# A change to a kernel

A Trainium2 kernel in raw Bass. Each change is traced through the code before it is run; then its result is given, and at the end why.

## The inputs

From the reference program:

~~~python
kernel_name = 'mk_seq_preln_d1_jaxref_r8_7ce3b1'
~~~

The reference program's inputs, by name, type and shape:

~~~text
L0_attn_x: float32 [4, 1024, 128]
L0_attn_Wqkv: float32 [128, 384]
L0_attn_Wout: float32 [128, 128]
L0_ffn_group_centroids: float32 [8, 128]
L0_ffn_expert_centroids: float32 [32, 128]
L0_ffn_bias: float32 [32]
L0_ffn_wg: float32 [32, 128, 256]
L0_ffn_wu: float32 [32, 128, 256]
L0_ffn_wd: float32 [32, 256, 128]
L0_ffn_sg: float32 [128, 256]
L0_ffn_su: float32 [128, 256]
L0_ffn_sd: float32 [256, 128]
~~~

## The kernel

This version passes the check below. Parts that the changes do not touch are left out, as marked.

~~~python
from collections import namedtuple
from contextlib import ExitStack
import concourse.bass as bass
from concourse import mybir
F32 = mybir.dt.float32
F32R = mybir.dt.float32r
BF16 = mybir.dt.bfloat16
U32 = mybir.dt.uint32
ALU = mybir.AluOpType
ACT = mybir.ActivationFunctionType
AX = mybir.AxisListType
P = 128
H, DH, WIN = 16, 8, 64
HALF = DH // 2
STRIP = 64
NS = P // STRIP
NG = H // NS
NPART = 6
Q_SLOTS = ((0, 1, 3), (3, 1, 2), (5, 1, 1))
K_SLOTS = ((1, 2, 3), (0, 4, 2), (2, 1, 1))
PEN_ROW = NPART * DH
PW = 2 * P
NX = 4
NU = PW // P * H // 4
NEG = -1e30
NE, NGR, TOPG, TOPK = 32, 8, 4, 4
EPG = NE // NGR
FF = 256
EPS = 1e-5
Tile = namedtuple("Tile", "n half b")
def tile_of(half, b):
    return Tile(2 * half + b, half, b)
def constants(N, T):
    import numpy as np
# ... lines 35 to 45 left out
    fields = {
# ... lines 47 to 53 left out
        "numbers": np.tile(np.arange(NE), (P, 1)),
        "first": np.tile(np.arange(NE) * (cap // P), (P, 1)),
        "limit": np.tile((np.arange(NE) + 1) * cap, (P, 1)),
# ... lines 57 to 60 left out
    at, where = 0, {}
    for name, a in fields.items():
        where[name] = (at, a.shape[1])
        at += a.shape[1]
    return np.concatenate([np.asarray(a, np.float32) for a in fields.values()], 1), where, cap
def block_kernel(nc, x, w_qkv, w_out, group_c, expert_c, bias, w_g, w_u, w_d, s_g, s_u, s_d, const, out, where, cap):
    BT, T, D = x.shape
    N = BT * T
    NT = N // P
    NP = N // PW
    NSLOT = NE * cap
    ST = cap // P
    ROW = D + 2
    OOB = float(1 << 20)
    QK_SCALE = float(DH) ** -0.5
    CH = cap // 2
    TAB = where["cos"][0]
    NM = N // 512
    DRAIN = 4
    EARLY = 6
    NR = 16
    CSTEPS = 2
    GROUPS = ((0, 2), (2, 4), (4, 12), (12, 20), (20, 28), (28, 32))
    def group_of(n):
        return [g for g, (first, last) in enumerate(GROUPS) if first <= 2 * n < last][0]
    NB = 3
    NZERO = 8
    FILL_ROWS = (0, 64, 112, P)
    NFILL = 4
    assert all(n * ST >= PW * k for k, n in enumerate(FILL_ROWS[:3])) and cap <= 3 * PW
    assert D == P and cap % P == 0 and NT % 2 == 0 and H * DH == D and T % PW == 0 and T // PW == NX
    x_v = x.rearrange("b (t p) d -> p (b t) d", p=P)
    out_v = out.rearrange("b (t p) d -> p (b t) d", p=P)
    slots_d = nc.dram_tensor("expert_slots", [NSLOT, ROW], F32, kind="Internal").ap()
    pairs_d = nc.dram_tensor("pair_results", [N * TOPK, D], F32, kind="Internal").ap()
    q_d = nc.dram_tensor("rotated_queries", [NP, NPART, DH, NS, NG * PW], BF16, kind="Internal").ap()
    k_d = nc.dram_tensor("rotated_keys", [NP, NPART, DH, NS, NG * (WIN + PW)], BF16, kind="Internal").ap()
    slots_v = slots_d.rearrange("(e p j) c -> e p (j c)", p=P, j=ST)
    pairs_v = pairs_d.rearrange("(p t k) d -> t p (k d)", p=P, k=TOPK)
    with ExitStack() as ctx:
        def sb(name, shape, dt=F32, stack=None):
            return (stack or ctx).enter_context(nc.sbuf_tensor(name, shape, dt))
        def sem(name):
            return ctx.enter_context(nc.semaphore(name))
        bank_pairs = [ctx.enter_context(nc.psum_tensor(f"banks{i}", [P, 2, 512], F32)) for i in range(4)]
        bank = [bank_pairs[i // 2][:, i % 2] for i in range(8)]
# ... lines 107 to 110 left out
        def field(name):
            at, n = where[name]
            return cst[:, at:at + n]
        ident = field("ident")
        numbers = field("numbers")
# ... lines 116 to 184 left out
        wgu = sb("wgu", [P, 2, 2, FF])
        wdn = sb("wdn", [P, 2, 2, D])
        fill = sb("fill", [P, ST, ROW])
        zero = sb("zero", [P, TOPK * D])
        xg = sb("xg", [P, 2, ST, ROW])
        ypair = sb("ypair", [P, 2, ST, 2])
        yidx = sb("yidx", [P, 2, ST], U32)
        with ExitStack() as attention_only:
            qS = sb("qS", [P, NX, NG, PW], BF16, attention_only)
# ... lines 194 to 197 left out
        xgT_parts = sb("xgT_parts", [P, 2, 2, cap], F32R)
        hact = sb("hact", [P, 2, 2, cap])
        sact = sb("sact", [P, 2, 2, 512])
        yout = sb("yout", [P, 2, ST, D])
        rload = sb("rload", [P, NR, TOPK, D])
        results = [rload[:, 2 * c:2 * c + 2] for c in range(NR // 2)]
# ... lines 204 to 209 left out
        pos_read slots slot_ready sh_gu sh_act sh_mul sh_down sh_added
        xgT_done xgT_hi xgT_lo wgu_hi wgu_lo gu_done h_act h_mul down_done y_evac ypair_ready yidx_ready half_sum comb_step stored""".split()
        S = namedtuple("Semaphores", names)(*[sem(n) for n in names])
        strips = [sem(f"strips{b}") for b in range(NX)]
        filled = [sem(f"filled{b}") for b in range(len(FILL_ROWS) - 1)]
        dispatched = [sem(f"dispatched{b}") for b in range(NB)]
        wgu_arrived = [sem(f"wgu_arrived{b}") for b in range(2)]
        wdn_arrived = [sem(f"wdn_arrived{b}") for b in range(2)]
        xg_arrived = [sem(f"xg_arrived{b}") for b in range(2)]
        y_sent = [sem(f"y_sent{b}") for b in range(2)]
        r_arrived = [sem(f"r_arrived{b}") for b in range(NR // 2)]
        def wait(eng, s, value):
            if not (isinstance(value, int) and value < 1):
                eng.wait_ge(s, value)
        def hold(eng):
            eng.nop(nofuse=True)
        def attention_steps(step):
            for tau in range(-1, NP + 6):
                step(*[tau - k if 0 <= tau - k < NP else None for k in (-1, 0, 2, 3, 4, 5, 6)])
        def lagged_steps(eng, step, count, ahead):
            FIRST = 3
            LAST = FIRST + (count - 1 - FIRST) // 2 * 2
            lags = range(-1 if ahead else 0, 2)
            def straight(n):
                step(*[tile_of((n - k) // 2, (n - k) % 2) if 0 <= n - k < count else None for k in lags])
            for n in range(-1 if ahead else 0, FIRST):
                straight(n)
            with eng.Fori(0, (LAST - FIRST) // 2) as i:
                for c in range(2):
                    step(*[tile_of(i + (FIRST + c - k) // 2, (FIRST + c - k) % 2) for k in lags])
            for n in range(LAST, count + 1):
                straight(n)
        block = ctx.enter_context(nc.Block())
        @block.sync
        def _(sp):
# ... lines 245 to 251 left out
            def load_wgu(e, c):
                sp.dma_start(wgu[:, c, 0], w_g[e]).then_inc(wgu_arrived[c], 16)
                sp.dma_start(wgu[:, c, 1], w_u[e]).then_inc(wgu_arrived[c], 16)
            def load_wdn(e, c):
                sp.dma_start(wdn[:, c], w_d[e].rearrange("(h p) n -> p h n", p=P)).then_inc(wdn_arrived[c], 16)
            def load_slots(e, c):
                sp.dma_start(xg[:, c].rearrange("p j c -> p (j c)"), slots_v[e]).then_inc(xg_arrived[c], 16)
            def zero_pairs():
                per = NT // NZERO
                for i in range(NZERO):
                    sp.dma_start(pairs_d.rearrange("(p t k) d -> p t (k d)", p=P, k=TOPK)[:, i * per:(i + 1) * per],
                                 zero[:, :].unsqueeze(1).broadcast_to([P, per, TOPK * D])).then_inc(S.zeroed, 16)
            def fill_slots(part, first, last):
                per = NE // NFILL
                lo, hi = FILL_ROWS[part:part + 2]
                for i in range(first, last):
                    sp.dma_start(slots_v[i * per:(i + 1) * per, lo:hi].rearrange("e p c -> p e c"),
                                 fill[lo:hi, :, :].rearrange("p j c -> p (j c)").unsqueeze(1)
                                 .broadcast_to([hi - lo, per, ST * ROW])).then_inc(filled[part], 16)
            def write_part(m, a):
                for w, (to, (first, step, count), lead) in enumerate(((q_d, Q_SLOTS[a], WIN), (k_d, K_SLOTS[a], 0))):
                    if w and a == 0:
                        sp.wait_ge(S.key_lead, m + 1)
                    rows = to[m, first:first + step * (count - 1) + 1:step].rearrange("n d s (g t) -> (d s g) n t", g=NG)
                    sp.dma_start(rows, parts[:, m % 2, a, w, lead:].unsqueeze(1)
                                 .broadcast_to([P, count, WIN + PW - lead])).then_inc(S.qk_written, 16)
# ... lines 278 to 307 left out
            zero_pairs()
            for b in range(NB):
                sp.wait_ge(dispatched[b], 16 * 2 * TOPK * len(range(b, NP, NB)))
            for e in range(2):
                load_slots(e, e)
            def reload(e, c):
                sp.wait_ge(S.xgT_done, 2 * (e - 1))
                sp.wait_ge(S.ypair_ready, e - 1)
                load_slots(e, c)
                sp.wait_ge(S.wgu_lo, e - 1)
                load_wgu(e, c)
            def reload_down(e, c):
                sp.wait_ge(S.down_done, e - 1)
                load_wdn(e, c)
            reload(2, 0)
            with sp.Fori(0, (NE - 4) // 2) as i:
                for k in (3, 4):
                    reload(2 * i + k, k % 2)
                    reload_down(2 * i + (k - 1), (k - 1) % 2)
            reload(NE - 1, 1)
            reload_down(NE - 2, 0)
            reload_down(NE - 1, 1)
            for b in range(2):
                sp.wait_ge(y_sent[b], 16 * ST * (NE // 2))
            sp.wait_ge(S.zeroed, 16 * NZERO)
            pairs_in = pairs_d.rearrange("(p t k) d -> p t (k d)", p=P, k=TOPK)
            def load_results(q):
                c = q % (NR // 2)
                sp.dma_start(results[c].rearrange("p t k d -> p (t k d)"),
                             pairs_in[:, 2 * q:2 * q + 2, :].rearrange("p t c -> p (t c)")).then_inc(r_arrived[c], 16)
# ... lines 338 to 343 left out
        def _(pool):
# ... lines 345 to 353 left out
            def first_power(group):
                first, last = GROUPS[group]
                pool.wait_ge(S.ve1_ready, group + 1)
                pool.wait_ge(S.cent_len, 1)
                g.tensor_tensor(pn[:, first:last], ve1[:, first:last], mhalf[:, 0:last - first], ALU.pow).then_inc(S.n_pow, 1)
            first_power(0)
            first_power(1)
# ... lines 361 to 370 left out
            def step(n, f, p, s, w, r, z):
                y = z - 1 if z is not None and 0 < z and z - 1 + 4 < NP else None
                def dispatch(m, j, k):
                    g.indirect_dma_start(
                        out=slots_d, out_offset=bass.IndirectOffsetOnAxis(ap=sidx[:, m % NB, j, k:k + 1], axis=0),
                        in_=xfe[:, m % NB, j, k, :], in_offset=None, bounds_check=NSLOT - 1,
                        oob_is_err=False).then_inc(dispatched[m % NB], 16)
                def paced(maxima_done):
                    if p is not None:
                        pool.wait_ge(S.p1_reduced, NU * p + maxima_done)
                        hold(pool)
# ... lines 382 to 385 left out
                def marked():
                    pool.wait_ge(S.route, 16 * r + 16)
                    wait(pool, S.pos_done, r)
                    if r == 0:
                        pool.wait_ge(S.casts, 6)
                    g.tensor_tensor(oh2[:, :, :, :], oh[:, :, 0:2], oh[:, :, 2:TOPK], ALU.add).then_inc(S.marks_added, 1)
                    pool.wait_ge(S.marks_added, 2 * r + 1)
                    m = marks[:, r % 2]
                    g.tensor_tensor(m[:, 1:3], oh2[:, :, 0], oh2[:, :, 1], ALU.add).then_inc(S.sel_ready, 1)
                    pool.wait_ge(S.sel_ready, r + 1)
                    wait(pool, S.acc_ready, r)
                    g.tensor_tensor(sum2[:, :], m[:, 1], m[:, 2], ALU.add).then_inc(S.marks_added, 1)
                    pool.wait_ge(S.marks_added, 2 * r + 2)
                    g.tensor_tensor(marks[:, 1 - r % 2, 0], m[:, 0], sum2[:, :], ALU.add).then_inc(S.acc_ready, 1)
                if y is not None:
                    paced(2)
                    dispatch(y, 1, 0)
                    if z is not None:
                        pool.wait_ge(S.pos_read, z + 1)
                        hold(pool)
                    dispatch(y, 1, 1)
                    paced(4)
                    dispatch(y, 1, 2)
                    if f is not None:
                        pool.wait_ge(S.rope_sum, f + 1)
                        hold(pool)
                    dispatch(y, 1, 3)
                if z is not None:
# ... lines 414 to 418 left out
                    pool.wait_ge(S.slot_ready, z + 1)
                    hold(pool)
                    paced(6)
                    dispatch(z, 0, 0)
                    if w is not None:
                        pool.wait_ge(S.ln2, 6 * w + 4)
                        hold(pool)
                    dispatch(z, 0, 1)
                    if n is not None:
                        pool.wait_ge(S.xn_ready, 2 * n + 2)
                        hold(pool)
                    dispatch(z, 0, 2)
                    paced(8)
# ... lines 432 to 434 left out
                            dispatch(z, 1, k)
                if w is not None:
                    pool.wait_ge(S.ln2, 6 * w + 6)
                    if w == 0:
                        pool.wait_ge(S.powers_set, 3)
                    wait(pool, S.xf_ready, 2 * (w - 1))
                    wait(pool, S.unit_ready, w - 1)
                    g.tensor_tensor(pout[:, w % 2], pin[:, :, :], powers[:, :, :], ALU.pow).then_inc(S.w_pow, 1)
                if r is not None:
                    marked()
            attention_steps(step)
            pool.wait_ge(S.zeroed, 16 * NZERO)
            def scatter(e, c, more):
                pool.wait_ge(S.yidx_ready, e + 1)
                for j in range(ST):
                    if j == 3 and more:
                        pool.wait_ge(S.h_mul, 4 * e + 8)
                    pool.wait_ge(S.y_evac, ST * e + (j + 1))
                    hold(pool)
                    g.indirect_dma_start(
                        out=pairs_d, out_offset=bass.IndirectOffsetOnAxis(ap=yidx[:, c, j:j + 1], axis=0),
                        in_=yout[:, c, j, :], in_offset=None, bounds_check=N * TOPK - 1,
                        oob_is_err=False).then_inc(y_sent[c], 16)
            with pool.Fori(0, NE // 2 - 1) as i:
                for c in range(2):
                    scatter(2 * i + c, c, True)
            scatter(NE - 2, 0, True)
            scatter(NE - 1, 1, False)
        @block.scalar
        def _(act):
            a = nc.scalar
            act.dma_start(wqkv[:, :], w_qkv).then_inc(S.wqkv_loaded, 16)
            act.dma_start(cent[0:NGR, :], group_c).then_inc(S.cent_loaded, 16)
            act.dma_start(cent[NGR:NGR + NE, :], expert_c).then_inc(S.cent_loaded, 16)
            act.dma_start(wout[:, :], w_out).then_inc(S.attn_w_loaded, 16)
            act.dma_start(bias_b[:, :], bias.rearrange("(o e) -> o e", o=1).broadcast_to([P, NE]))\
               .then_inc(S.attn_w_loaded, 16)
            act.wait_ge(S.cent_loaded, 32)
            a.activation(cent_sq[:, :], cent[:, :], ACT.Square, accum_out=cent_n[:, 0:1]).then_inc(S.cent_sum, 1)
            act.wait_ge(S.const_loaded, 16)
            a.copy(vals[:, :, :, :, :, :].rearrange("p x j b h c -> p (x j b h c)"),
                   field("zero").broadcast_to([P, 2 * 2 * 2 * H * 32])).then_inc(S.vals_zero, 1)
            def shared_silu(m):
                for h in range(2):
                    act.wait_ge(S.sh_gu, 4 * m + (2 * h + 1))
                    wait(act, S.sh_down, m - 1)
                    a.activation(sact[:, m % 2, h], bank[h][:, :], ACT.Silu).then_inc(S.sh_act, 1)
            def step(n, f, p, s, w, r, z):
                def exponentials(j, c):
                    if s is not None:
                        wait(act, S.pv_done, 2 * (s - 1) + (j + 1))
                        for st in range(NS):
                            u = 4 * j + NS * c + st
                            act.wait_ge(S.p2_scores, NU * s + (u + 1))
                            a.activation(pt[:, u], bank[2 + st][:, :], ACT.Exp, scale=QK_SCALE).then_inc(S.exp_done, 1)
                def values_out(m, j):
                    if m is not None:
                        act.wait_ge(S.pv_done, 2 * m + (j + 1))
                        wait(act, S.pvT_done, 2 * m - 1 + j)
                        a.copy(pvT[:, j], bank[6][:, :]).then_inc(S.pv_evac, 1)
                def middle():
                    if f is not None:
                        act.wait_ge(S.split_rest, f + 1)
                        a.copy(parts[:, f % 2, 1, :, WIN:], r1[:, :, :]).then_inc(S.split_mid, 1)
# ... lines 499 to 502 left out
                if n is not None:
                    act.wait_ge(S.off1_ready, group_of(n) + 1)
                    wait(act, S.xnT_done, n)
                    for t in (2 * n, 2 * n + 1):
                        a.activation(xn[:, t % 2], x_all[:, t, :], ACT.Identity, bias=off1[:, t:t + 1], scale=pn[:, t:t + 1])\
                         .then_inc(S.xn_ready, 1)
                exponentials(0, 0)
                if r is not None:
                    act.wait_ge(S.off2_ready, r + 1)
                    wait(act, dispatched[r % NB], 16 * 2 * TOPK * (r // NB))
                    for j in range(2):
                        a.activation(xfe[:, r % NB, j, :, 0:D], x_all[:, 2 * r + j:2 * r + j + 1, :].broadcast_to([P, TOPK, D]),
                                     ACT.Identity, bias=off2[:, j:j + 1], scale=pout[:, r % 2, 0, j:j + 1])\
                         .then_inc(S.xf_ready, 1)
                if z is not None:
# ... lines 518 to 575 left out
                    act.wait_ge(S.mT_done, p + 1)
                    wait(act, S.p2_scores, NU * p)
                    a.copy(mT[:, :], bank[7][:, :].bitcast(BF16)[:, 0:PW]).then_inc(S.mT_evac, 1)
            attention_steps(step)
            for m in range(DRAIN, EARLY):
                shared_silu(m)
            def expert_step(en, e, ed):
                def silu(ch):
                    for h in range(2):
                        act.wait_ge(S.gu_done, 8 * e.n + (4 * ch + 2 * h + 1))
                        a.activation(hact[:, e.b, h, ch * CH:(ch + 1) * CH], bank[2 + h][:, 0:CH], ACT.Silu)\
                         .then_inc(S.h_act, 1)
                if en is not None:
                    act.wait_ge(wgu_arrived[en.b], 32 * (en.half + 1))
                    wait(act, S.gu_done, 8 * (en.n - 1))
                    a.copy(wgu_parts[:, en.b, 0], wgu[:, en.b]).then_inc(S.wgu_hi, 1)
                if e is not None:
                    wait(act, S.down_done, e.n - 1)
                    silu(0)
                if ed is not None:
                    act.wait_ge(S.down_done, ed.n + 1)
                    wait(act, y_sent[ed.b], 16 * ST * ed.half)
                    act.wait_ge(S.ypair_ready, ed.n + 1)
                    hold(act)
                    for j in range(ST):
                        a.activation(yout[:, ed.b, j], bank[6 + j // 4][:, j % 4 * D:(j % 4 + 1) * D], ACT.Copy,
                                     scale=ypair[:, ed.b, j, 1:2]).then_inc(S.y_evac, 1)
                if e is not None:
                    silu(1)
            lagged_steps(act, expert_step, NE, True)
            for m in range(EARLY, NM):
                shared_silu(m)
            with act.Fori(0, NT // 2) as i:
                act.wait_ge(S.comb_step, CSTEPS * (i + 1))
                act.dma_start(out_v[:, bass.ds(2 * i, 2), :], x_all[:, bass.ds(2 * i, 2), :]).then_inc(S.stored, 16)
            act.wait_ge(S.stored, 16 * NT // 2)
        @block.tensor
        def _(pe):
            mm = nc.tensor.matmul
            pe.wait_ge(S.const_loaded, 16)
            pe.wait_ge(S.wqkv_loaded, 16)
            def shared_gate_up(m):
# ... lines 618 to 622 left out
                for h in range(2):
                    cols = slice(h * P, (h + 1) * P)
                    wait(pe, S.sh_act, 2 * m + (h - 1) if m else 0)
                    mm(bank[h][:, :], sgw[:, cols], xfT_all[:, m * 512:(m + 1) * 512], start=True, stop=True).then_inc(S.sh_gu, 1)
                    wait(pe, S.sh_mul, 2 * m + (h - 1) if m else 0)
                    mm(bank[2 + h][:, :], suw[:, cols], xfT_all[:, m * 512:(m + 1) * 512], start=True, stop=True)\
                      .then_inc(S.sh_gu, 1)
            def shared_down(m):
                pe.wait_ge(S.sh_mul, 2 * m + 2)
                if m == 0:
                    pe.wait_ge(S.onorm, NP)
                if m == 1:
                    pe.wait_ge(S.x1_ready, NP)
                wait(pe, S.sh_added, m - 1)
                for j in range(4):
                    for h in range(2):
                        last = mm(bank[6 + m % 2][:, j * D:(j + 1) * D], sact[:, m % 2, h, j * P:(j + 1) * P], sdw[:, h, :],
                                  start=(h == 0), stop=(h == 1))
                last.then_inc(S.sh_down, 1)
            def step(n, f, p, s, w, r, z):
                def first_scores(j, c):
# ... lines 644 to 652 left out
                    for st in range(NS):
                        rows = slice(STRIP * st, STRIP * (st + 1))
                        for hb in range(2):
                            mm(bank[st][hb * WIN:(hb + 1) * WIN, :].rearrange("p (c j) -> p c j", c=4),
                               ident_b[rows, rows], maskq_b[rows, :].unsqueeze(1).broadcast_to([STRIP, 4, P]),
                               start=True, stop=False, skip_group_check=True)
# ... lines 659 to 716 left out
                def norm_turned():
                    pe.wait_ge(S.xn_ready, 2 * f + 2)
                    if z is not None:
                        pe.wait_ge(S.sc_ready, z + 1)
                    wait(pe, S.rope_s, f)
                    for j in range(2):
                        last = nc.tensor.transpose(bank[5][:, j * P:(j + 1) * P], xn[:, j], ident)
                    last.then_inc(S.xnT_done, 1)
                def projection_swapped():
                    pe.wait_ge(S.xnT_evac, f + 1)
                    if f == 0:
                        pe.wait_ge(S.swapped, 6)
                    for c in range(2):
                        last = mm(bank[5][:, c * PW:(c + 1) * PW], wsw[:, c], xT_all[:, WIN + f * PW:WIN + (f + 1) * PW],
                                  start=True, stop=True)
                    last.then_inc(S.proj_done, 1)
# ... lines 733 to 820 left out
                if p is not None:
# ... lines 822 to 826 left out
                    for j in range(2):
                        at = WIN + p * PW + j * P
                        last = mm(bank[4][:, j * D:(j + 1) * D], xT_all[:, at:at + P], wqkv[:, 2 * D:3 * D],
                                  start=True, stop=True)
                    last.then_inc(S.v_done, 1)
                if p is not None:
                    first_scores(1, 1)
                if r is not None:
                    pe.wait_ge(S.xfT_evac, r + 1)
                    for j in range(2):
                        at = PW + j * (NGR + NE)
                        last = mm(bank[5][:, at:at + NGR + NE], xfT_all[:, r * PW + j * P:r * PW + (j + 1) * P],
                                  centT[:, :], start=True, stop=True)
                    last.then_inc(S.router_done, 1)
                if w == NP - 1:
# ... lines 842 to 867 left out
            def expert_step(en, e, ed):
                def gate_up(ch):
                    for h in range(2):
                        for w in range(2):
                            wait(pe, (S.h_act, S.h_mul)[w],
                                 4 * e.n + (2 * ch + h - 1) if not isinstance(e.n, int) or e.n else 2 * ch + h - 1)
                            for wp, xp in ((0, 0), (0, 1), (1, 0)):
                                last = mm(bank[2 + 2 * w + h][:, 0:CH],
                                          wgu_parts[:, e.b, wp, w, h * P:(h + 1) * P],
                                          xgT_parts[:, e.b, xp, ch * CH:(ch + 1) * CH],
                                          start=(wp + xp == 0), stop=(wp == 1))
                            last.then_inc(S.gu_done, 1)
                if en is not None:
                    pe.wait_ge(xg_arrived[en.b], 16 * (en.half + 1))
                    wait(pe, S.xgT_lo, 2 * en.n)
                    for j in range(ST):
                        tt = nc.tensor.transpose(bank[j // 4][:, j % 4 * P:(j % 4 + 1) * P], xg[:, en.b, j, 0:D],
                                                 ident[:, :])
                        if j == 3 or j == ST - 1:
                            tt.then_inc(S.xgT_done, 1)
                if e is not None:
                    pe.wait_ge(S.wgu_hi, e.n + 1)
                    pe.wait_ge(S.wgu_lo, e.n + 1)
                    pe.wait_ge(S.xgT_lo, 2 * e.n + 2)
                    gate_up(0)
                if ed is not None:
                    pe.wait_ge(wdn_arrived[ed.b], 16 * (ed.half + 1))
                    pe.wait_ge(S.h_mul, 4 * ed.n + 4)
                    wait(pe, S.y_evac, ST * ed.n)
                    for j in range(ST):
                        for h in range(2):
                            last = mm(bank[6 + j // 4][:, j % 4 * D:(j % 4 + 1) * D],
                                      hact[:, ed.b, h, j * P:(j + 1) * P], wdn[:, ed.b, h, :],
                                      start=(h == 0), stop=(h == 1))
                    last.then_inc(S.down_done, 1)
                if e is not None:
                    gate_up(1)
            lagged_steps(pe, expert_step, NE, True)
            pe.wait_ge(S.h_act, 4 * NE)
            pe.wait_ge(S.h_mul, 4 * NE)
            pe.wait_ge(S.y_evac, ST * NE)
            for m in range(EARLY, NM):
                shared_gate_up(m)
                if m > EARLY:
                    shared_down(m - 1)
            shared_down(NM - 1)
        @block.vector
        def _(dve):
            v = nc.vector
            v.memset(ones_b[:, :], 1.0).then_inc(S.casts, 1)
            dve.wait_ge(S.wqkv_loaded, 16)
            for w in range(2):
# ... lines 920 to 923 left out
                v.tensor_copy(wp[:, w].rearrange("p (d s g) -> p d s g", s=NS, g=NG),
                              wqkv[:, w * D:(w + 1) * D].rearrange("p (g s d) -> p d s g", s=NS, d=DH))\
                 .then_inc(S.swapped, 1)
            def statistics(first, last):
                for t in range(first, last):
                    v.bn_stats(st1[:, t], x_all[:, t, :]).then_inc(S.st1_done, 1)
                for t in range(first, last):
                    dve.wait_ge(S.st1_done, t + 1)
                    hold(dve)
                    v.bn_aggr(mv1[:, t], st1[:, t]).then_inc(S.mv1_done, 1)
            def variances(group):
                first, last = GROUPS[group]
                dve.wait_ge(S.mv1_done, last)
                v.tensor_scalar(ve1[:, first:last], mv1[:, first:last, 1], EPS, None, ALU.add).then_inc(S.ve1_ready, 1)
            def offsets(group):
                first, last = GROUPS[group]
                dve.wait_ge(S.n_pow, group + 1)
                v.scalar_tensor_tensor(off1[:, first:last], mv1[:, first:last, 0], -1.0, pn[:, first:last], ALU.mult, ALU.mult)\
                 .then_inc(S.off1_ready, 1)
            dve.wait_ge(S.x_first, 16)
# ... lines 944 to 948 left out
            def shared_product(m):
                for h in range(2):
                    dve.wait_ge(S.sh_act, 2 * m + (h + 1))
                    dve.wait_ge(S.sh_gu, 4 * m + (2 * h + 2))
                    v.tensor_tensor(sact[:, m % 2, h], sact[:, m % 2, h], bank[2 + h][:, :], ALU.mult).then_inc(S.sh_mul, 1)
            def shared_add(m):
                dve.wait_ge(S.sh_down, m + 1)
                xs = x_all[:, 4 * m:4 * m + 4, :]
                v.tensor_tensor(xs, xs, bank[6 + m % 2][:, :].rearrange("p (t d) -> p t d", d=D), ALU.add)\
                 .then_inc(S.sh_added, 1)
            def step(n, f, p, s, w, r, z):
# ... lines 960 to 962 left out
                def maxima(j, c):
                    dve.wait_ge(S.p1_scores, NU * p + 4 * j + NS * (c + 1))
                    v.tensor_reduce(mx[:, j, :, 4 * c:4 * c + 4], bank_pairs[0][:, :, :].rearrange("p s (c j) -> p s c j", c=4),
                                    AX.X, ALU.max).then_inc(S.p1_reduced, NS)
                top = mx[:, :, :, :].rearrange("p j s g -> p (j s) g")
                minus_part = lambda part: mp[:, :, :, part * NG:(part + 1) * NG].rearrange("p j s g -> p (j s) g")
                def minus():
                    dve.wait_ge(S.p1_reduced, NU * (p + 1))
                    wait(dve, S.mT_done, p)
                    if p == 0:
                        dve.wait_ge(S.fills, 3)
                    v.tensor_scalar(minus_part(0), top, -1.0, None, ALU.mult).then_inc(S.negm, 1)
                    dve.wait_ge(S.negm, 2 * p + 1)
                    v.scalar_tensor_tensor(minus_part(1), top, -1.0, minus_part(0), ALU.mult,
                                           ALU.subtract).then_inc(S.negm, 1)
                def rotate():
# ... lines 979 to 988 left out
                    for q, (t, bk, done) in ((1, (tb, bank[5], S.rope_s)), (0, (ta, bank[4], S.rope_c))):
                        dve.wait_ge(S.proj_done, 2 * f + 2 - q)
                        v.tensor_tensor(t[:, :, :], bk[:, :].rearrange("p (c t) -> p c t", c=2),
                                        tabs[:, q:q + 1, at:at + PW].broadcast_to([P, 2, PW]), ALU.mult).then_inc(done, 1)
                        if group and q:
                            statistics(group[0] + 5, group[0] + 7)
# ... lines 995 to 1004 left out
                def rest():
                    dve.wait_ge(S.split_hi, f + 1)
                    wait(dve, S.split_mid, f)
                    v.tensor_tensor(r1[:, :, :], rr[:, :, :], parts[:, f % 2, 0, :, WIN:], ALU.subtract).then_inc(S.split_rest, 1)
                def low():
                    dve.wait_ge(S.split_mid, f + 1)
                    wait(dve, S.qk_written, 16 * 6 * (f - 1))
                    v.tensor_tensor(parts[:, f % 2, 2, :, WIN:], r1[:, :, :], parts[:, f % 2, 1, :, WIN:], ALU.subtract).then_inc(S.split_lo, 1)
                def normalise():
                    sums = bank_pairs[3][:, :, :].rearrange("p j (h d) -> p j h d", h=H)
                    dve.wait_ge(S.pvT_done, 2 * w + 2)
                    v.reciprocal(rec[:, :, :], sums[:, :, :, DH]).then_inc(S.recip, 1)
                    wait(dve, S.oT_done, w)
                    dve.wait_ge(S.recip, w + 1)
                    v.tensor_tensor(on[:, :, :].rearrange("p j (h d) -> p j h d", h=H), sums[:, :, :, 0:DH],
                                    rec[:, :, :].unsqueeze(3).broadcast_to([P, 2, H, DH]), ALU.mult).then_inc(S.onorm, 1)
                def add_attention():
                    dve.wait_ge(S.wout_done, w + 1)
                    xs = x_all[:, 2 * w:2 * w + 2, :]
                    v.tensor_tensor(xs, xs, bank[7][:, PW:2 * PW].rearrange("p (j d) -> p j d", j=2), ALU.add)\
                     .then_inc(S.x1_ready, 1)
                def second_stats():
                    dve.wait_ge(S.x1_ready, w + 1)
                    for j in range(2):
                        hold(dve)
                        v.bn_stats(st2[:, j], row(2 * w + j)).then_inc(S.ln2, 1)
                    for j in range(2):
                        dve.wait_ge(S.ln2, 6 * w + 1 + j)
                        hold(dve)
                        v.bn_aggr(mv2[:, w % 2, j], st2[:, j]).then_inc(S.ln2, 1)
                def lengths():
                    var = mv2[:, w % 2, :, 1]
                    dve.wait_ge(S.ln2, 6 * w + 4)
                    wait(dve, S.w_pow, w)
                    v.tensor_scalar(pin[:, 0:2], var.unsqueeze(1).broadcast_to([P, 2, 2]), EPS, None, ALU.add).then_inc(S.ln2, 1)
                    v.tensor_scalar(pin[:, 2], var, float(D), 1e-24 * EPS, ALU.mult, ALU.max).then_inc(S.ln2, 1)
                def second_norm():
                    dve.wait_ge(S.w_pow, r + 1)
                    wait(dve, S.xf_ready, 2 * r)
                    v.scalar_tensor_tensor(off2[:, :], mv2[:, r % 2, :, 0], -1.0, pout[:, r % 2, 0], ALU.mult, ALU.mult)\
                     .then_inc(S.off2_ready, 1)
                    v.tensor_tensor(unit[:, :], pout[:, r % 2, 1], pout[:, r % 2, 2], ALU.mult).then_inc(S.unit_ready, 1)
                def scores():
                    dve.wait_ge(S.router_done, r + 1)
                    dve.wait_ge(S.unit_ready, r + 1)
                    v.tensor_tensor(sc[:, :, :], bank[5][:, PW:PW + 2 * (NGR + NE)].rearrange("p (j e) -> p j e", j=2),
                                    unit[:, :].unsqueeze(2).broadcast_to([P, 2, NGR + NE]), ALU.mult)\
                     .then_inc(S.sc_ready, 1)
                    dve.wait_ge(S.sc_ready, r + 1)
                    if r == 0:
                        dve.wait_ge(S.attn_w_loaded, 16 * 2)
                    v.tensor_tensor(es[:, :, :], sc[:, :, NGR:NGR + NE],
                                    bias_b[:, :].unsqueeze(1).broadcast_to([P, 2, NE]), ALU.add).then_inc(S.route, 1)
# ... lines 1058 to 1072 left out
                def masked():
                    dve.wait_ge(S.route, 16 * r + 7)
                    v.tensor_scalar(gpen[:, :, :], gsel[:, :, :], 1e9, -1e9, ALU.mult, ALU.add).then_inc(S.route, 1)
                    v.tensor_tensor(by_group(es2[:, :, :]), by_group(es[:, :, :]),
                                    gsel[:, :, :].unsqueeze(3).broadcast_to([P, 2, NGR, EPG]), ALU.mult)\
                     .then_inc(S.route, 1)
                    dve.wait_ge(S.route, 16 * r + 9)
                    v.tensor_tensor(by_group(es[:, :, :]), by_group(es2[:, :, :]),
                                    gpen[:, :, :].unsqueeze(3).broadcast_to([P, 2, NGR, EPG]), ALU.add)\
                     .then_inc(S.route, 1)
                def experts():
                    dve.wait_ge(S.route, 16 * r + 10)
                    for j in range(2):
                        hold(dve)
                        v.max(em8[:, j], es[:, j]).then_inc(S.route, 1)
                    for j in range(2):
                        dve.wait_ge(S.route, 16 * r + 11 + j)
                        hold(dve)
                        v.max_index(ei8[:, j], em8[:, j], es[:, j]).then_inc(S.route, 1)
                    wait(dve, S.gate_exp, 2 * r)
                    v.tensor_tensor(ed4[:, :, :], em8[:, :, 0:TOPK], em8[:, :, 0:1].broadcast_to([P, 2, TOPK]),
                                    ALU.subtract).then_inc(S.route, 1)
                def mark():
                    dve.wait_ge(S.route, 16 * r + 14)
                    wait(dve, S.acc_ready, r)
                    v.tensor_tensor(oh[:, :, :, :], numbers.unsqueeze(1).unsqueeze(1).broadcast_to([P, 2, TOPK, NE]),
                                    ei8[:, :, 0:TOPK].unsqueeze(3).broadcast_to([P, 2, TOPK, NE]), ALU.is_equal)\
                     .then_inc(S.route, 1)
                def places():
                    dve.wait_ge(S.pos_done, z + 1)
                    both = bank[4][:, 0:2 * NE].rearrange("p (j e) -> p j e", j=2)
                    v.tensor_tensor(over[:, :, :], both, field("limit").unsqueeze(1).broadcast_to([P, 2, NE]), ALU.is_ge)\
                     .then_inc(S.slots, 1)
                    dve.wait_ge(S.slots, 2 * z + 1)
                    v.scalar_tensor_tensor(place[:, :, :], over[:, :, :], OOB, both, ALU.mult, ALU.add)\
                     .then_inc(S.pos_read, 1)
                def chosen():
                    dve.wait_ge(S.pos_read, z + 1)
                    v.tensor_tensor(ohp[:, :, :, :], oh[:, :, :, :],
                                    place[:, :, :].unsqueeze(2).broadcast_to([P, 2, TOPK, NE]), ALU.mult).then_inc(S.slots, 1)
                    dve.wait_ge(S.slots, 2 * z + 2)
                    wait(dve, dispatched[z % NB], 16 * 2 * TOPK * (z // NB))
                    with nc.allow_low_precision("one whole number and zeros"):
                        v.tensor_reduce(sidx[:, z % NB], ohp[:, :, :, :], AX.X, ALU.add).then_inc(S.slot_ready, 1)
                def gates():
                    dve.wait_ge(S.gate_exp, 2 * z + 2)
                    v.reciprocal(exr[:, :], exs[:, :]).then_inc(S.gate_done, 1)
                    dve.wait_ge(S.gate_done, 2 * z + 1)
                    v.tensor_tensor(xfe[:, z % NB, :, :, D + 1], ex4[:, :, :],
                                    exr[:, :].unsqueeze(2).broadcast_to([P, 2, TOPK]), ALU.mult).then_inc(S.gate_done, 1)
                def at(m, operation, *args):
                    if m is not None:
                        operation(*args)
# ... lines 1126 to 1168 left out
                if f == 0:
                    dve.wait_ge(S.const_loaded, 16)
                    for copy in (v.tensor_copy(ident_b[:, :], ident),
                                 v.tensor_copy(before_b[:, :], field("before")),
                                 v.tensor_copy(maskq_b[:, :], field("maskq")),
                                 v.tensor_copy(eye2_b[:, :], field("eye2")),
                                 v.tensor_copy(marks[:, 0, 0], field("first"))):
                        copy.then_inc(S.casts, 1)
                    dve.wait_ge(S.cent_len, 3)
# ... lines 1178 to 1200 left out
            def expert_step(en, e, ed):
                def times_up(ch):
                    for h in range(2):
                        dve.wait_ge(S.h_act, 4 * e.n + (2 * ch + h + 1))
                        dve.wait_ge(S.gu_done, 8 * e.n + (4 * ch + 2 * h + 2))
                        hs = hact[:, e.b, h, ch * CH:(ch + 1) * CH]
                        v.tensor_tensor(hs, hs, bank[4 + h][:, 0:CH], ALU.mult).then_inc(S.h_mul, 1)
                if ed is not None:
                    dve.wait_ge(S.ypair_ready, ed.n + 1)
                    wait(dve, y_sent[ed.b], 16 * ST * ed.half)
                    v.tensor_copy(yidx[:, ed.b], ypair[:, ed.b, :, 0]).then_inc(S.yidx_ready, 1)
                if en is not None:
                    dve.wait_ge(xg_arrived[en.b], 16 * (en.half + 1))
                    wait(dve, S.gu_done, 8 * (en.n - 1))
                    hi, lo = xgT_parts[:, en.b, 0], xgT_parts[:, en.b, 1]
                    halves = ((bank[0], 0, 4 * P), (bank[1], 4 * P, cap))
                    for q, (bk, at, to) in enumerate(halves):
                        dve.wait_ge(S.xgT_done, 2 * en.n + (q + 1))
                        v.tensor_copy(hi[:, at:to], bk[:, 0:to - at]).then_inc(S.xgT_hi, 1)
                    for q, (bk, at, to) in enumerate(halves):
                        dve.wait_ge(S.xgT_hi, 2 * en.n + (q + 1))
                        v.tensor_tensor(lo[:, at:to], bk[:, 0:to - at], hi[:, at:to].bitcast(F32), ALU.subtract)\
                         .then_inc(S.xgT_lo, 1)
                if e is not None:
                    times_up(0)
                if en is not None:
                    dve.wait_ge(S.wgu_hi, en.n + 1)
                    v.tensor_tensor(wgu_parts[:, en.b, 1], wgu[:, en.b], wgu_parts[:, en.b, 0].bitcast(F32),
                                    ALU.subtract).then_inc(S.wgu_lo, 1)
                if e is not None:
                    times_up(1)
                if en is not None:
                    wait(dve, S.yidx_ready, en.n - 1)
                    wait(dve, S.y_evac, ST * (en.n - 1))
                    v.tensor_copy(ypair[:, en.b], xg[:, en.b, :, D:ROW]).then_inc(S.ypair_ready, 1)
            lagged_steps(dve, expert_step, NE, True)
            for m in range(EARLY, NM):
                shared_product(m)
# ... lines 1239 to 1243 left out
_INS = ["L0_attn_x", "L0_attn_Wqkv", "L0_attn_Wout", "L0_ffn_group_centroids", "L0_ffn_expert_centroids",
        "L0_ffn_bias", "L0_ffn_wg", "L0_ffn_wu", "L0_ffn_wd", "L0_ffn_sg", "L0_ffn_su", "L0_ffn_sd"]
def kernel(**inputs):
# ... lines 1247 to 1249 left out
    from concourse.bass_utils import run_bass_kernel_spmd as _run
    nc = _bacc.Bacc("TRN2", target_bir_lowering=False, num_devices=1)
    arrays, args = {}, []
    for name in _INS:
        a = _np.ascontiguousarray(inputs[name])
        arrays[f"in_{name}_dram"] = a
        args.append(nc.dram_tensor(f"in_{name}_dram", a.shape, _mybir.dt.from_np(a.dtype), kind="ExternalInput").ap())
# ... lines 1257 to 1259 left out
    args.append(nc.dram_tensor("constants_dram", const.shape, _mybir.dt.float32, kind="ExternalInput").ap())
    args.append(nc.dram_tensor("out_0_dram", shape, _mybir.dt.float32, kind="ExternalOutput").ap())
    block_kernel(nc, *args, where, cap)
    r = _run(nc, [arrays], core_ids=[0])
    return r.results[0]["out_0_dram"]
~~~

## The check

Each version is built for the chip and then run in the instruction-level simulator with its race detector on. The run must end, and the outputs must be finite and agree with the reference within bounds. A version can fail by a data race, a semaphore race, a deadlock, NaN or inf, wrong values, a read of memory that it has not written, or a refusal by the build. The simulator fills memory that was never written with NaN and refuses most reads of bytes that still belong to an earlier tile.

## Change 1, to the kernel above

~~~diff
--- before.py
+++ after.py
@@ -80,6 +80,7 @@
     EARLY = 6
     NR = 16
     CSTEPS = 2
+    FIRST_DOWN = 3
     GROUPS = ((0, 2), (2, 4), (4, 12), (12, 20), (20, 28), (28, 32))
     def group_of(n):
         return [g for g, (first, last) in enumerate(GROUPS) if first <= 2 * n < last][0]
@@ -221,6 +222,9 @@
         def wait(eng, s, value):
             if not (isinstance(value, int) and value < 1):
                 eng.wait_ge(s, value)
+        def down_bank(j):
+            at = j % FIRST_DOWN * D
+            return bank[6 + j // FIRST_DOWN][:, at:at + D]
         def hold(eng):
             eng.nop(nofuse=True)
         def attention_steps(step):
@@ -317,7 +321,7 @@
                 sp.wait_ge(S.wgu_lo, e - 1)
                 load_wgu(e, c)
             def reload_down(e, c):
-                sp.wait_ge(S.down_done, e - 1)
+                sp.wait_ge(S.down_done, 2 * (e - 1))
                 load_wdn(e, c)
             reload(2, 0)
             with sp.Fori(0, (NE - 4) // 2) as i:
@@ -444,11 +448,9 @@
                     marked()
             attention_steps(step)
             pool.wait_ge(S.zeroed, 16 * NZERO)
-            def scatter(e, c, more):
+            def scatter(e, c):
                 pool.wait_ge(S.yidx_ready, e + 1)
                 for j in range(ST):
-                    if j == 3 and more:
-                        pool.wait_ge(S.h_mul, 4 * e + 8)
                     pool.wait_ge(S.y_evac, ST * e + (j + 1))
                     hold(pool)
                     g.indirect_dma_start(
@@ -457,9 +459,9 @@
                         oob_is_err=False).then_inc(y_sent[c], 16)
             with pool.Fori(0, NE // 2 - 1) as i:
                 for c in range(2):
-                    scatter(2 * i + c, c, True)
-            scatter(NE - 2, 0, True)
-            scatter(NE - 1, 1, False)
+                    scatter(2 * i + c, c)
+            scatter(NE - 2, 0)
+            scatter(NE - 1, 1)
         @block.scalar
         def _(act):
             a = nc.scalar
@@ -585,23 +587,28 @@
                         act.wait_ge(S.gu_done, 8 * e.n + (4 * ch + 2 * h + 1))
                         a.activation(hact[:, e.b, h, ch * CH:(ch + 1) * CH], bank[2 + h][:, 0:CH], ACT.Silu)\
                          .then_inc(S.h_act, 1)
+                def results_out(first, last):
+                    hold(act)
+                    for j in range(first, last):
+                        a.activation(yout[:, ed.b, j], down_bank(j), ACT.Copy,
+                                     scale=ypair[:, ed.b, j, 1:2]).then_inc(S.y_evac, 1)
                 if en is not None:
                     act.wait_ge(wgu_arrived[en.b], 32 * (en.half + 1))
                     wait(act, S.gu_done, 8 * (en.n - 1))
                     a.copy(wgu_parts[:, en.b, 0], wgu[:, en.b]).then_inc(S.wgu_hi, 1)
                 if e is not None:
-                    wait(act, S.down_done, e.n - 1)
+                    wait(act, S.down_done, 2 * (e.n - 1))
                     silu(0)
                 if ed is not None:
-                    act.wait_ge(S.down_done, ed.n + 1)
                     wait(act, y_sent[ed.b], 16 * ST * ed.half)
                     act.wait_ge(S.ypair_ready, ed.n + 1)
-                    hold(act)
-                    for j in range(ST):
-                        a.activation(yout[:, ed.b, j], bank[6 + j // 4][:, j % 4 * D:(j % 4 + 1) * D], ACT.Copy,
-                                     scale=ypair[:, ed.b, j, 1:2]).then_inc(S.y_evac, 1)
+                    act.wait_ge(S.down_done, 2 * ed.n + 1)
+                    results_out(0, FIRST_DOWN)
                 if e is not None:
                     silu(1)
+                if ed is not None:
+                    act.wait_ge(S.down_done, 2 * ed.n + 2)
+                    results_out(FIRST_DOWN, ST)
             lagged_steps(act, expert_step, NE, True)
             for m in range(EARLY, NM):
                 shared_silu(m)
@@ -877,6 +884,13 @@
                                           xgT_parts[:, e.b, xp, ch * CH:(ch + 1) * CH],
                                           start=(wp + xp == 0), stop=(wp == 1))
                             last.then_inc(S.gu_done, 1)
+                def down(first, last):
+                    for j in range(first, last):
+                        for h in range(2):
+                            done = mm(down_bank(j),
+                                      hact[:, ed.b, h, j * P:(j + 1) * P], wdn[:, ed.b, h, :],
+                                      start=(h == 0), stop=(h == 1))
+                    done.then_inc(S.down_done, 1)
                 if en is not None:
                     pe.wait_ge(xg_arrived[en.b], 16 * (en.half + 1))
                     wait(pe, S.xgT_lo, 2 * en.n)
@@ -893,15 +907,13 @@
                 if ed is not None:
                     pe.wait_ge(wdn_arrived[ed.b], 16 * (ed.half + 1))
                     pe.wait_ge(S.h_mul, 4 * ed.n + 4)
-                    wait(pe, S.y_evac, ST * ed.n)
-                    for j in range(ST):
-                        for h in range(2):
-                            last = mm(bank[6 + j // 4][:, j % 4 * D:(j % 4 + 1) * D],
-                                      hact[:, ed.b, h, j * P:(j + 1) * P], wdn[:, ed.b, h, :],
-                                      start=(h == 0), stop=(h == 1))
-                    last.then_inc(S.down_done, 1)
+                    wait(pe, S.y_evac, ST * ed.n - (ST - FIRST_DOWN))
+                    down(0, FIRST_DOWN)
                 if e is not None:
                     gate_up(1)
+                if ed is not None:
+                    wait(pe, S.y_evac, ST * ed.n)
+                    down(FIRST_DOWN, ST)
             lagged_steps(pe, expert_step, NE, True)
             pe.wait_ge(S.h_act, 4 * NE)
             pe.wait_ge(S.h_mul, 4 * NE)
@@ -1217,13 +1229,13 @@
                     for q, (bk, at, to) in enumerate(halves):
                         dve.wait_ge(S.xgT_done, 2 * en.n + (q + 1))
                         v.tensor_copy(hi[:, at:to], bk[:, 0:to - at]).then_inc(S.xgT_hi, 1)
+                if e is not None:
+                    times_up(0)
+                if en is not None:
                     for q, (bk, at, to) in enumerate(halves):
                         dve.wait_ge(S.xgT_hi, 2 * en.n + (q + 1))
                         v.tensor_tensor(lo[:, at:to], bk[:, 0:to - at], hi[:, at:to].bitcast(F32), ALU.subtract)\
                          .then_inc(S.xgT_lo, 1)
-                if e is not None:
-                    times_up(0)
-                if en is not None:
                     dve.wait_ge(S.wgu_hi, en.n + 1)
                     v.tensor_tensor(wgu_parts[:, en.b, 1], wgu[:, en.b], wgu_parts[:, en.b, 0].bitcast(F32),
                                     ALU.subtract).then_inc(S.wgu_lo, 1)
~~~

### Trace

1. The hunks, in order.
 - `FIRST_DOWN = 3` is added.
 - `down_bank(j)` is added: bank 6 + j // 3, columns (j % 3)·128.
 - SP `reload_down`: the wait on `down_done` becomes 2(e−1); it guards `wdn`.
 - Pool `scatter`: the parameter `more` and the wait `h_mul` ≥ 4e+8 at j = 3 go.
 - ACT: `results_out(first, last)` is added; the evacuation into `yout` is split around `silu(1)`; the waits on `down_done` are doubled.
 - PE: `down(first, last)` is added; the down projection is split around `gate_up(1)`, with two `y_evac` waits.
 - DVE: the `lo` subtraction of `xgT_parts` moves behind `times_up(0)`.

2. Shapes. ST = cap // P. The assertion `n * ST >= PW * k` with 64·ST ≥ 256 and 112·ST ≥ 512 gives ST ≥ 5, and `cap <= 3 * PW` gives ST ≤ 6. `down_bank` sends j = 0, 1, 2 to bank 6 at columns 0, 128, 256, and j = 3, 4 (5) to bank 7 at the same columns. The largest column is 384 of 512, and no index reaches bank 8. `down(3, ST)` is never empty, so `done` is bound. Each j opens with `start=(h == 0)` and closes at once with h = 1. Does the next j's start flag destroy the previous sum? The Trainium skill says the flag clears written-bits over the bank and not data, and the earlier group has already ended, so its values stay.

3. Counts of `down_done`. Each expert now gives 2. In program order PE raises it to 2·ed+1 after bank 6 and to 2·ed+2 after bank 7; matmuls complete in program order by the same skill. Printed waiters:
 - `reload_down(e)` replaces expert e−2 in `wdn[:, c]`, which is finished at 2(e−2)+2 = 2(e−1). Equal to the code.
 - ACT `wait(act, S.down_done, 2 * (e.n - 1))` before `silu(0)` overwrites `hact[e.b]` of expert e−2: again 2(e−1).
 - The results waits are 2·ed+1 and 2·ed+2. For ed = 0 they are 1 and 2, for ed = 15 they are 31 and 32, for ed = 31 they are 63 and 64.

 For e = 0 and 1 the ACT value is below 1 and is skipped, rightly, since both `hact` slots are new to the experts. No printed wait keeps the old scale.

4. Counts of `y_evac`. ACT still gives ST per expert, in order j = 0..ST−1. Before writing bank 6 for ed, PE needs the first three of ed−1: ST(ed−1)+3 = ST·ed−(ST−3), the code's value. With ST = 6, ed = 1 gives 3, ed = 2 gives 9, ed = 31 gives 183. For ed = 0 it is −3, an int, skipped. Bank 7 waits for ST·ed, the whole of ed−1. Can PE write bank 6 while ACT still reads bank 7? Yes, but those are different banks, which do not collide. The reverse pair, PE in bank 7 and ACT in bank 6, is safe for the same reason. In the rolled loop the first ed is 2, so the register expression is positive.

5. Does any cycle arise from the split? For step n, e = n, ed = n−1, en = n+1; take n = 5.
 - PE: transposes for 6, `gate_up(0)` of 5, `down(0, 3)` of 4, `gate_up(1)` of 5, `down(3, ST)` of 4.
 - ACT: `wgu_hi` of 6, `silu(0)` of 5, results 0..2 of 4, `silu(1)` of 5, the rest of 4.
 - DVE: yidx of 4, `hi` of 6, `times_up(0)` of 5, `lo` of 6, `wgu_lo` of 6, `times_up(1)` of 5, ypair of 6.

 `gate_up(1)` needs only chunk 0 of `h_act` and `h_mul`, both reachable beforehand: `silu(0)` precedes ACT's results wait and `times_up(0)` precedes `lo`. ACT's first results need `down(0, 3)`, which precedes `gate_up(1)` on PE. `down(3, ST)` needs `y_evac` of expert 3, ended in ACT step 4. The order is consistent.
 At n = −1 only en = 0 acts, so `lo` runs without `times_up`. At n = 32 only ed = 31 acts, and both downs run back to back. `silu(0)` of 5 waits for 8, the second down of expert 3, at the end of PE step 4; nothing in that step needs ACT step 5.

6. The moved `lo`. PE's `gate_up(0)` of 5 needs `xgT_lo` ≥ 12, given in DVE step 4. `lo` of 6 raises it to 14, which PE needs for the transposes of 7 and for `gate_up(0)` of 6, both in step 6. Do banks 0 and 1 hold their data until the later `lo`? The transposes of 7 wait for `xgT_lo` ≥ 14, so they do. `wait(dve, S.gu_done, 8 * (en.n - 1))` still precedes every write into `xgT_parts[:, en.b]`: for en = 6 it is 40, all reads of experts 0 to 4. The read of `hi` keeps its `xgT_hi` wait.

7. `ypair` and `yout`. ypair of 6 overwrites slot 0, used as ACT's scale for expert 4, now partly after `silu(1)`. The DVE line `wait(dve, S.y_evac, ST * (en.n - 1))` waits for 5·ST, all of experts 0..4, hence for the second part too. Could that hold up the producer? ACT's second part needs `silu(1)` of 5 and `down(3, ST)` of 4; neither needs DVE beyond `times_up(0)` of 5, already issued. The slot's yidx copy is covered by `yidx_ready` ≥ 5. `yout[ed.b]` is guarded by `y_sent[ed.b]` ≥ 16·ST·half before the first part; that count includes every DMA of ed−2, so it covers the second part as well. `hold(act)` follows the `down_done` wait in both parts.

8. Pool. The removed `h_mul` wait named neither `yout`, `yidx` nor `pairs_d`. The scatter still waits for `yidx_ready` ≥ e+1 and for `y_evac` ≥ ST·e+j+1 per row block, so the data exist. `yidx` is overwritten only after the full `y_sent` count. Removing a wait cannot add a cycle here, and `scatter(NE - 1, 1)` keeps the right arity.

9. SP. `reload_down(2i+k−1)` for expert 4 waits for 6, experts 0..2, given at the end of PE step 3. The next item, `reload(6, 0)`, serves PE step 5, and `wdn` of 4 is also first needed in step 5. Does SP's in-order blocking starve PE step 4, which needs `xg` of 5? `reload(5, 1)` precedes that `reload_down(4)` in issue, and it depends on `reload_down(3)`, waiting for 4, at the end of step 2. Closed. The closing `reload_down(31)` waits for 60, experts 0..29, at PE step 30, before its use in step 32.

10. The tail and the hidden lines. PE waits for `y_evac` = ST·NE before `shared_gate_up` and `shared_down` reuse banks, which covers both banks 6 and 7. Before ed = 0, what orders those banks against `shared_down` lies partly in omitted lines; bank 6 is first written at the same place as before, bank 7 later. The omitted combine lines cannot be checked for uses of `down_done`.

11. Weighing. No printed wait is mis-scaled, no bank is shared by two engines at once, and no cycle was found. The riskiest new access is ACT's late read of bank 7 and `ypair` after `silu(1)`; PE's `wait(pe, S.y_evac, ST * ed.n)` and DVE's `wait(dve, S.y_evac, ST * (en.n - 1))` close it. The forecast is a pass.

Verdict before the run: it passes the check (chance of passing: 90 in 100).

### Result

The version passed the check. It also gave the right result on a Trainium2 chip.

## Why change 1 passed

A near version failed with a data race:

~~~text
PsumBankConflict: PSUM bank conflict (core 0): Activation READ(banks3) and the earlier PE WRITE(banks3) both use PSUM bank 6, partitions 0-31, and nothing orders them: the earlier instruction is PE instruction #4576 and engine Activation is only synchronized with PE instructions through #4562.
Prior Instruction I-8083 :  PE Matmult out=[dt.float32@banks3_set+384:[[1024, 128], [1, 128]]] in=[dt.float32@wdn_set+128:[[512, 128], [1, 128]], dt.float32@hact_set+1024:[[2560, 128], [1, 128]]] start_tensor_calc=False stop_tensor_calc=True tile_size=(128, 128) tile_position=(0, 0) 
[cut]
~~~

From that version to this one:

~~~diff
--- before.py
+++ after.py
@@ -223,4 +223,7 @@
             if not (isinstance(value, int) and value < 1):
                 eng.wait_ge(s, value)
+        def down_bank(j):
+            at = j % FIRST_DOWN * D
+            return bank[6 + j // FIRST_DOWN][:, at:at + D]
         def hold(eng):
             eng.nop(nofuse=True)
@@ -588,5 +591,5 @@
                     hold(act)
                     for j in range(first, last):
-                        a.activation(yout[:, ed.b, j], bank[6 + j // 4][:, j % 4 * D:(j % 4 + 1) * D], ACT.Copy,
+                        a.activation(yout[:, ed.b, j], down_bank(j), ACT.Copy,
                                      scale=ypair[:, ed.b, j, 1:2]).then_inc(S.y_evac, 1)
                 if en is not None:
@@ -885,5 +888,5 @@
                     for j in range(first, last):
                         for h in range(2):
-                            done = mm(bank[6 + j // 4][:, j % 4 * D:(j % 4 + 1) * D],
+                            done = mm(down_bank(j),
                                       hact[:, ed.b, h, j * P:(j + 1) * P], wdn[:, ed.b, h, :],
                                       start=(h == 0), stop=(h == 1))
~~~

The easiest place to break is the moment when PE starts `down(FIRST_DOWN, ST)` while ACT is still copying out the first three row blocks of the same expert. PE's wait there, `wait(pe, S.y_evac, ST * ed.n)`, covers only earlier experts, so nothing orders the two. `down_bank(j)` keeps them apart: j = 0 to 2 lie in bank 6 and j from 3 on in bank 7.

The near version kept `bank[6 + j // 4]`, which puts j = 3 in bank 6 at column 384. Its message names that write: `banks3_set+384`. The offset `hact_set+1024` is 640 + 3·128, so cap = 640, ST = 5, and the write is h = 1 of j = 3. ACT was synchronized through PE #4562, the write is #4576. The 14 instructions fit 12 matmuls of `gate_up(1)` and two of j = 3, so #4562 is likely the last matmul of `down(0, FIRST_DOWN)`, and the reader likely one of ACT's first three copies.

The Trainium skill's PSUM rule decides: a TensorE write and a ScalarE access in one bank and quadrant at once collide, even at disjoint columns. For the next expert, `ST * ed.n - (ST - FIRST_DOWN)` makes PE wait until bank 6 has been read. The near version on a chip: not run.

The trace in hindsight. The forecast was right. Steps 2 and 4 decided it: the `down_bank` map, and the remark that PE in bank 7 with ACT in bank 6 is safe, which is the pair that collided in the near version. Step 11 ranked the late read of bank 7 and `ypair` highest, while the near run shows the bank of j = 3 as the sharper risk. Step 4's sample values took ST = 6; the message fixes ST = 5, giving 3, 8 and 153 for ed = 1, 2 and 31, and −2 for ed = 0, still skipped. Step 10 left the banks' earlier use by the shared expert to omitted lines; the pass settles that for the simulator, and the chip run gave the right result.

To carry over. When a group of matmul outputs is split so that a reader starts on the first part while PE writes the second, check that the two parts lie in different PSUM banks or quadrants, or that a wait orders the two; disjoint columns of one bank and quadrant are not enough.
